# A change to a kernel

A Trainium2 kernel in Tile for eight cores. Each change is traced through the code before it is run; then its result is given, and at the end why.

## The inputs

From the reference program:

~~~python
kernel_name = 'mk_xattn_seq_d2_seqx_r4_5b1a90'
~~~

The reference program's inputs, by name, type and shape, before any split over the cores:

~~~text
x: bfloat16 [4, 1024, 320]
ctx_768: bfloat16 [4, 64, 192]
L0_xattn_Wq: bfloat16 [320, 320]
L0_xattn_Wk: bfloat16 [192, 320]
L0_xattn_Wv: bfloat16 [192, 320]
L0_xattn_Wo: bfloat16 [320, 320]
L0_xattn_bo: bfloat16 [320]
L1_xattn_Wq: bfloat16 [320, 320]
L1_xattn_Wk: bfloat16 [192, 320]
L1_xattn_Wv: bfloat16 [192, 320]
L1_xattn_Wq_ca: bfloat16 [4, 320]
L1_xattn_Wk_ca: bfloat16 [192, 320]
L1_xattn_Wv_ca: bfloat16 [192, 320]
L1_xattn_Wout: bfloat16 [320, 320]
L1_xattn_b_out: bfloat16 [320]
~~~

## The kernel

This version passes the check below. Lines that stand in the diff are not repeated here, as marked.

~~~python
import numpy as np
import ml_dtypes
import concourse.bass as bass
import concourse.tile as tile
from concourse import mybir
from concourse.libnrt import PhysicalAddress, logical_to_physical_core_id
from concourse.kernels.custom_comms.operand import get_peer_info
BF = mybir.dt.bfloat16
F32 = mybir.dt.float32
AF = mybir.ActivationFunctionType
ALU = mybir.AluOpType
AX = mybir.AxisListType
GROUPS = [list(range(8))]
CH = [(0, 120), (120, 120), (240, 80)]
QC = [(0, 128), (128, 128), (256, 64)]
def _peer(arm, dst):
    base = arm.logical - arm.logical % 8
    pa = PhysicalAddress.from_phys(logical_to_physical_core_id(base + dst, arm.node_id_4), node_id=arm.node_id_4)
    return get_peer_info(arm.pa, pa)
def _source(arm, src):
    base = arm.logical - arm.logical % 8
# ... lines 22 to 28 stand in the diff
    parts = {}
    parts["ident"] = np.eye(128)
    pr = np.arange(4)[None, :, None]
    c = np.arange(128)[None, None, :]
    pp = p[:, :, None]
    parts["mk0"] = ((pp // 32 == pr) & (((pp % 32) < 16) == (c < 64))).reshape(128, 512)
    h = np.arange(20)[None, :]
    parts["mv0"] = (p < 64) == (h % 2 == 0)
    c = np.arange(120)[None, :]
    parts["mk1"] = (p < 40) == (c < 60)
    parts["mk2"] = (p < 40) == (np.arange(2)[None, :] == 0)
    h = np.arange(8)[None, :]
    parts["mv1"] = (p < 60) == (h % 2 == 0)
    parts["mcq"] = (p // 40) == np.arange(3)[None, :]
    cc = np.arange(3)[None, :, None]
    hh = np.arange(8)[None, None, :]
    parts["mv2"] = ((cc * 3 + pp // 40) == hh).reshape(128, 24)
    t = np.arange(32)[None, :]
    parts["ob2"] = (p // 4) == (t // 4)
    off = {}
    cols = []
    o = 0
    for k, v in parts.items():
        v = np.asarray(v, np.float32)
        w = v.shape[1] + (v.shape[1] % 2)
        vv = np.zeros((128, w), np.float32)
        vv[:, : v.shape[1]] = v
        off[k] = (o, v.shape[1])
        o += w
        cols.append(vv)
    pack = np.concatenate(cols, 1).astype(bf)
    idx = np.linspace(0, 191, 1024).astype(np.int64)
    e = np.zeros((2, 97, 512), np.float32)
    for half in range(2):
        j = np.arange(97)[:, None] + 95 * half
        e[half] = j == idx[None, 512 * half : 512 * half + 512]
    return pack, off, e.astype(bf)
def kernel(tc, ins, outs):
    nc = tc.nc
    out = outs[0]
# ... lines 69 to 77 stand in the diff
    with ExitStack() as es:
        wp = es.enter_context(tc.tile_pool(name="wp", bufs=1))
# ... lines 80 to 326 stand in the diff
                    mm(ps[:, 1, 194:388], x1T[:, 1, ts_], cb[:, 1, 0, :], True, True)
                else:
# ... lines 329 to 338 stand in the diff
                            po2[w][:, h, :],
                            p2[:, hh, 97 * w : 97 * w + 97],
                            x1a[:, t, h, :],
# ... lines 342 to 351 stand in the diff
                rcv[:], send[:], remote_sem=sem_x, pid=pr.peer_pid, routing_id=pr.peer_routing_id,
# ... lines 353 to 428 stand in the diff
        ):
            r = arm.logical % 8
            if r == 0:
                inc = sum(_source(arm, q).peer_dma_mask.bit_count() for q in range(1, 8))
                for t in range(4):
                    cc.wait_inc(sem_t[t], inc, acquire=[gath[:, t]])
                    eng = nc.sync if t % 2 == 0 else nc.scalar
                    eng2 = nc.scalar if t % 2 == 0 else nc.sync
                    eng2.dma_start(out=out_f[t, :, 0], in_=res[:, t, :])
                    eng.dma_start(out=out_f[t, :, 1:8], in_=gath[:, t])
            else:
                pr = _peer(arm, 0)
                for t in range(4):
                    cc.remote_dma(
                        gath[:, t, r - 1, :], res[:, t, :], remote_sem=sem_t[t], pid=pr.peer_pid,
                        routing_id=pr.peer_routing_id, dma_engine_mask=pr.peer_dma_mask,
                    )
~~~

## The check

Each version is built for the chip and then run in the instruction-level simulator with its race detector on. The run must end, and the outputs must be finite and agree with the reference within bounds. A version can fail by a data race, a semaphore race, a deadlock, NaN or inf, wrong values, a read of memory that it has not written, or a refusal by the build. The simulator fills memory that was never written with NaN and refuses most reads of bytes that still belong to an earlier tile. Tile gives a tile its slot at its first write; tiles of one tag take their slots in the order in which the code first writes them, while other ready work may be reordered; a deadlock over slots is found when the kernel is built. The race detector takes semaphore waits and drains, with what follows from them, as order. Queue order serves between TensorE's matmuls and transposes, except in the row-tile case below; on another engine it does not order a compute instruction's write after an earlier compute instruction's read, whatever the distance. It also counts as data races, when nothing orders them, two engines on one PSUM bank and 32-partition quadrant, reads included; two matmuls from different row tiles of one tiling mode into one bank and quadrant; and two Pool instructions in which different Q7 cores both read or both write the same 16 partitions, the cores being counted from each operand's start partition. A wait on an engine's compute instruction covers its earlier compute instructions. Most reads of SBUF or PSUM bytes last written under another tensor's name are refused, padding included.

## Change 1, to the kernel above

~~~diff
--- before.py
+++ after.py
@@ -22,7 +22,10 @@
     pa = PhysicalAddress.from_phys(logical_to_physical_core_id(base + src, arm.node_id_4), node_id=arm.node_id_4)
     return get_peer_info(pa, arm.pa)
 def input_shard_spec():
-    return {}
+    return {
+        "x": (("core_a", "core_b"), "hbm", None),
+        "ctx_768": (("core_a", "core_b"), None, None),
+    }
 def _consts():
     bf = ml_dtypes.bfloat16
     p = np.arange(128)[:, None]
@@ -69,9 +72,6 @@
     pack, off, emat = _consts()
     pack_d = nc.inline_tensor(pack, name="cpack")
     e_d = nc.inline_tensor(emat.reshape(194, 512), name="emat")
-    pid = nc.partition_id()
-    half = pid % 2
-    b = pid // 2
     x_d = ins["x"].rearrange("b s h -> (b s) h")
     ctx_d = ins["ctx_768"].rearrange("b s h -> (b s) h")
     from contextlib import ExitStack
@@ -80,247 +80,285 @@
         sp = es.enter_context(tc.tile_pool(name="sp", bufs=1))
         rot = es.enter_context(tc.tile_pool(name="rot", bufs=3))
         psS = es.enter_context(tc.tile_pool(name="psS", bufs=2, space=bass.MemoryType.PSUM))
-        psO = es.enter_context(tc.tile_pool(name="psO", bufs=4, space=bass.MemoryType.PSUM))
-        def w320(name, eng):
+        psA = es.enter_context(tc.tile_pool(name="psA", bufs=2, space=bass.MemoryType.PSUM))
+        psT = es.enter_context(tc.tile_pool(name="psT", bufs=2, space=bass.MemoryType.PSUM))
+        def S(shape, dt=F32):
+            return psS.tile(shape, dt, name="ps", tag="ps")
+        def A(shape, dt=F32):
+            return psA.tile(shape, dt, name="pa", tag="pa")
+        def T(shape, dt=F32):
+            return psT.tile(shape, dt, name="pt", tag="pt")
+        def mm(o, l, r, start, stop):
+            nc.tensor.matmul(o, l, r, start=start, stop=stop)
+        V, G, ACT, PE = nc.vector, nc.gpsimd, nc.scalar, nc.tensor
+        warm = wp.tile([128, 256], BF, name="warm")
+        V.memset(warm[:], 0.0)
+        xr = wp.tile([128, 4, 320], BF, name="xr")
+        x_v = x_d.rearrange("(t p) h -> p t h", p=128)
+        ctx2 = wp.tile([128, 192], BF, name="ctx2")
+        cst = wp.tile([128, pack.shape[1]], BF, name="cst")
+        def w320(name, eng, eng2=None):
             t = wp.tile([120, 3, 320], BF, name="w_" + name)
             d = ins[name]
             eng.dma_start(out=t[:, 0:2, :], in_=d[0:240, :].rearrange("(k p) n -> p k n", p=120))
-            eng.dma_start(out=t[0:80, 2, :], in_=d[240:320, :])
+            (eng2 or eng).dma_start(out=t[0:80, 2, :], in_=d[240:320, :])
             return t
         def w192(name, eng):
             t = wp.tile([96, 2, 320], BF, name="w_" + name)
             eng.dma_start(out=t[:], in_=ins[name].rearrange("(k p) n -> p k n", p=96))
             return t
-        cst = wp.tile([128, pack.shape[1]], BF, name="cst")
-        nc.gpsimd.dma_start(out=cst[:], in_=pack_d[:, :])
-        def C(k, rows=128):
-            o, n = off[k]
-            return cst[0:rows, o : o + n]
-        ident = C("ident")
-        xr = wp.tile([128, 4, 320], BF, name="xr")
-        nc.sync.dma_start(out=xr[:], in_=x_d[bass.ds(pid * 512, 512), :].rearrange("(t p) h -> p t h", p=128))
-        ctx2 = wp.tile([128, 192], BF, name="ctx2")
-        for d in range(2):
-            nc.scalar.dma_start(out=ctx2[64 * d : 64 * d + 64, :], in_=ctx_d[bass.ds(b * 64, 64), :])
-        wk0 = w192("L0_xattn_Wk", nc.scalar)
-        wq0 = w320("L0_xattn_Wq", nc.sync)
-        wv0 = w192("L0_xattn_Wv", nc.scalar)
+        NA = off["mv0"][0]
+        ACT.dma_start(out=ctx2[0:64, :], in_=ctx_d[:, :])
+        nc.sync.dma_start(out=ctx2[64:128, :], in_=ctx_d[:, :])
+        ACT.dma_start(out=cst[:, 0:NA], in_=pack_d[:, 0:NA])
+        nc.sync.dma_start(out=xr[:, 0:2, :], in_=x_v[:, 0:2, :])
+        wk0 = w192("L0_xattn_Wk", ACT)
+        wq0 = w320("L0_xattn_Wq", nc.sync, ACT)
+        wv0 = w192("L0_xattn_Wv", nc.sync)
+        nc.sync.dma_start(out=xr[:, 2:4, :], in_=x_v[:, 2:4, :])
+        G.dma_start(out=cst[:, NA:], in_=pack_d[:, NA:])
         wo0 = w320("L0_xattn_Wo", nc.sync)
         bo0 = wp.tile([1, 320], BF, name="bo0")
         nc.sync.dma_start(out=bo0[:], in_=ins["L0_xattn_bo"].rearrange("(o h) -> o h", o=1))
+        wk1 = w192("L1_xattn_Wk", G)
+        wq1 = w320("L1_xattn_Wq", G)
+        wqca = wp.tile([4, 320], BF, name="wqca")
+        G.dma_start(out=wqca[:], in_=ins["L1_xattn_Wq_ca"][:, :])
+        pid = G.partition_id()
+        half = pid % 2
         caX = wp.tile([4, 194], BF, name="caX")
-        nc.gpsimd.dma_start(out=caX[:, 0:97], in_=ctx_d[bass.ds(b * 64 + 60, 4), bass.ds(half * 95, 97)])
-        nc.gpsimd.dma_start(out=caX[:, 97:194], in_=ctx_d[bass.ds(b * 64 + 60, 4), bass.ds(95 - half * 95, 97)])
-        wqca = wp.tile([4, 320], BF, name="wqca")
-        nc.gpsimd.dma_start(out=wqca[:], in_=ins["L1_xattn_Wq_ca"][:, :])
-        wk1 = w192("L1_xattn_Wk", nc.gpsimd)
-        wq1 = w320("L1_xattn_Wq", nc.gpsimd)
-        wv1 = w192("L1_xattn_Wv", nc.gpsimd)
-        wkca = w192("L1_xattn_Wk_ca", nc.gpsimd)
-        wvca = w192("L1_xattn_Wv_ca", nc.gpsimd)
-        wout = w320("L1_xattn_Wout", nc.gpsimd)
+        G.dma_start(out=caX[:, 0:97], in_=ctx_d[60:64, bass.ds(half * 95, 97)])
+        G.dma_start(out=caX[:, 97:194], in_=ctx_d[60:64, bass.ds(95 - half * 95, 97)])
+        wkca = w192("L1_xattn_Wk_ca", nc.sync)
+        wv1 = w192("L1_xattn_Wv", nc.sync)
+        wvca = w192("L1_xattn_Wv_ca", nc.sync)
+        wout = w320("L1_xattn_Wout", nc.sync)
         bout = wp.tile([97, 320], BF, name="bout")
-        nc.gpsimd.dma_start(out=bout[:], in_=ins["L1_xattn_b_out"].rearrange("(o h) -> o h", o=1).to_broadcast([97, 320]))
+        nc.sync.dma_start(out=bout[:], in_=ins["L1_xattn_b_out"].rearrange("(o h) -> o h", o=1).to_broadcast([97, 320]))
         emt = wp.tile([97, 512], BF, name="emt")
-        nc.gpsimd.dma_start(out=emt[:], in_=e_d[bass.ds(half * 97, 97), :])
-        ones1 = wp.tile([1, 128], BF, name="ones1")
-        nc.vector.memset(ones1[:], 1.0)
-        x1a = sp.tile([128, 4, 8, 41], BF, name="x1a")
-        x1c = sp.tile([128, 4, 320], BF, name="x1c")
-        nc.gpsimd.memset(x1a[:, :, :, 40:41], 1.0)
-        vb0 = sp.tile([128, 20, 17], BF, name="vb0")
-        vb1 = sp.tile([120, 8, 41], BF, name="vb1")
-        nc.gpsimd.tensor_copy(out=vb0[:, :, 16:17], in_=C("mv0").unsqueeze(2))
-        nc.gpsimd.tensor_copy(out=vb1[:, :, 40:41], in_=C("mv1", 120).unsqueeze(2))
+        G.dma_start(out=emt[:], in_=e_d[bass.ds(half * 97, 97), :])
         rcv = sp.tile([97, 328], F32, name="rcv")
         gath = sp.tile([128, 4, 7, 320], BF, name="gath")
         res = sp.tile([128, 4, 320], BF, name="res")
         cc = es.enter_context(tc.collective(replica_groups=GROUPS, shared_outs=[rcv[:], gath[:]], sems=5))
         sem_x, sem_t = cc.sems[0], cc.sems[1:5]
-        def mm(o, l, r, start, stop):
-            nc.tensor.matmul(o, l, r, start=start, stop=stop)
+        def C(k, rows=128):
+            o, n = off[k]
+            return cst[0:rows, o : o + n]
+        ident = C("ident")
+        ones1 = wp.tile([1, 128], BF, name="ones1")
+        V.memset(ones1[:], 1.0)
+        wex = wp.tile([1, 2], F32, name="wex")
+        ACT.activation(wex[:], ones1[:, 0:2], AF.Exp)
+        x1a = sp.tile([128, 4, 8, 41], BF, name="x1a")
+        x1c = sp.tile([128, 4, 320], BF, name="x1c")
+        V.memset(x1a[:, :, :, 40:41], 1.0)
+        vb0 = sp.tile([128, 20, 17], BF, name="vb0")
+        vb1 = sp.tile([120, 8, 41], BF, name="vb1")
+        G.tensor_copy(out=vb0[:, :, 16:17], in_=C("mv0").unsqueeze(2))
+        G.tensor_copy(out=vb1[:, :, 40:41], in_=C("mv1", 120).unsqueeze(2))
+        pw = A([128, 256])
+        for _ in range(14):
+            mm(pw[:], warm[:, 0:128], warm[:], True, True)
         ctxT = sp.tile([96, 2, 128], BF, name="ctxT")
-        pt = psO.tile([96, 2, 128], BF, name="po", tag="po")
+        pt = T([96, 2, 128], BF)
         for k in range(2):
-            nc.tensor.transpose(pt[:, k, :], ctx2[:, 96 * k : 96 * k + 96], ident)
-        nc.vector.tensor_copy(out=ctxT[:], in_=pt[:])
+            PE.transpose(pt[:, k, :], ctx2[:, 96 * k : 96 * k + 96], ident)
+        V.tensor_copy(out=ctxT[:], in_=pt[:])
         ctxE = sp.tile([96, 2, 120], BF, name="ctxE")
-        nc.gpsimd.tensor_copy(
+        G.tensor_copy(
             out=ctxE[:].rearrange("p k (d s) -> p k d s", d=2),
             in_=ctxT[:].rearrange("p k (d s) -> p k d s", d=2)[:, :, :, 0:60],
         )
         kbz = []
+        pk = T([128, 3, 128])
         for ci, (m0, m) in enumerate(QC):
-            pk = psO.tile([128, 128], F32, name="po", tag="po")
             for k in range(2):
-                mm(pk[0:m, :], wk0[:, k, m0 : m0 + m], ctxT[:, k, :], k == 0, k == 1)
-            ks = rot.tile([128, 128], BF, name="ks")
-            nc.scalar.copy(ks[0:m, :], pk[0:m, :])
+                mm(pk[0:m, ci, :], wk0[:, k, m0 : m0 + m], ctxT[:, k, :], k == 0, k == 1)
+        for ci, (m0, m) in enumerate(QC):
             npair = m // 32
             kz = sp.tile([128, npair, 128], BF, name=f"kbz{ci}")
-            nc.vector.tensor_tensor(
+            V.tensor_tensor(
                 out=kz[0:m],
-                in0=ks[0:m, :].unsqueeze(1).to_broadcast([m, npair, 128]),
+                in0=pk[0:m, ci, :].unsqueeze(1).to_broadcast([m, npair, 128]),
                 in1=C("mk0", m).rearrange("p (a c) -> p a c", a=4)[:, 0:npair, :],
                 op=ALU.mult,
             )
             kbz.append(kz)
         xT = sp.tile([120, 3, 512], BF, name="xT")
         qT = [sp.tile([128, 512], BF, name=f"qT{ci}") for ci in range(3)]
-        pv = psO.tile([128, 320], F32, name="po", tag="po")
+        def xq(hf):
+            cs = slice(256 * hf, 256 * hf + 256)
+            for ci, (c0, cn) in enumerate(CH):
+                pt = (A if hf == 0 else T)([120, 256], BF)
+                for tt in range(2):
+                    PE.transpose(pt[0:cn, 128 * tt : 128 * tt + 128], xr[:, 2 * hf + tt, c0 : c0 + cn], ident)
+                if hf == 0:
+                    ACT.copy(xT[0:cn, ci, cs], pt[0:cn, :])
+                else:
+                    V.tensor_copy(out=xT[0:cn, ci, cs], in_=pt[0:cn, :])
+            for ci, (m0, m) in enumerate(QC):
+                pq = (A if hf == 0 else T)([128, 256])
+                for k, (c0, cn) in enumerate(CH):
+                    mm(pq[0:m, :], wq0[0:cn, k, m0 : m0 + m], xT[0:cn, k, cs], k == 0, k == 2)
+                if hf == 0:
+                    ACT.copy(qT[ci][0:m, cs], pq[0:m, :])
+                else:
+                    V.tensor_copy(out=qT[ci][0:m, cs], in_=pq[0:m, :])
+        xq(0)
+        pv = T([128, 320])
         for k in range(2):
             mm(pv[:], ctxT[:, k, :], wv0[:, k, :], k == 0, k == 1)
-        nc.vector.tensor_tensor(
+        V.tensor_tensor(
             out=vb0[:, :, 0:16],
             in0=pv[:].rearrange("p (h d) -> p h d", d=16),
             in1=C("mv0").unsqueeze(2).to_broadcast([128, 20, 16]),
             op=ALU.mult,
         )
-        for hf in range(2):
+        kv = sp.tile([80, 4, 128], BF, name="kv")
+        wqT = sp.tile([80, 4, 320], BF, name="wqT")
+        ak = sp.tile([120, 3, 4, 128], BF, name="ak")
+        wk2 = sp.tile([120, 3, 32], BF, name="wk2")
+        v2b = sp.tile([120, 3, 8, 4], BF, name="v2b")
+        v2w = sp.tile([32, 320], BF, name="v2w")
+        cb = sp.tile([120, 3, 3, 194], BF, name="cb")
+        def pre_cb(ci):
+            c0, cn = CH[ci]
+            pk = T([120, 194])
+            mm(pk[0:cn, :], wqca[:, c0 : c0 + cn], caX[:], True, True)
+            nh = cn // 40
+            V.tensor_tensor(
+                out=cb[0:cn, ci, 0:nh, :],
+                in0=pk[0:cn, :].unsqueeze(1).to_broadcast([cn, nh, 194]),
+                in1=C("mcq", cn)[:, 0:nh].unsqueeze(2).to_broadcast([cn, nh, 194]),
+                op=ALU.mult,
+            )
+        def pre_k():
+            pk = T([80, 4, 128])
+            for j in range(4):
+                for k in range(2):
+                    mm(pk[:, j, 0:120], wk1[:, k, 80 * j : 80 * j + 80], ctxE[:, k, :], k == 0, k == 1)
+                for k in range(2):
+                    mm(pk[:, j, 120:124], wkca[:, k, 80 * j : 80 * j + 80], ctxT[:, k, 60:64], k == 0, k == 1)
+            V.tensor_tensor(
+                out=kv[:, :, 0:120], in0=pk[:, :, 0:120], in1=C("mk1", 80).unsqueeze(1).to_broadcast([80, 4, 120]), op=ALU.mult
+            )
+            V.tensor_tensor(
+                out=kv[:, :, 120:128].rearrange("p j (a t) -> p j a t", a=2),
+                in0=pk[:, :, 120:124].unsqueeze(2).to_broadcast([80, 4, 2, 4]),
+                in1=C("mk2", 80).unsqueeze(1).unsqueeze(3).to_broadcast([80, 4, 2, 4]),
+                op=ALU.mult,
+            )
+        def pre_wqT(jj):
+            pt = T([80, 2, 320], BF)
+            for j2 in range(2):
+                j = 2 * jj + j2
+                for c0, cn in CH:
+                    PE.transpose(
+                        pt[:, j2, c0 : c0 + cn], wq1[0:cn, c0 // 120, 80 * j : 80 * j + 80], ident[0:cn, 0:cn]
+                    )
+            V.tensor_copy(out=wqT[:, 2 * jj : 2 * jj + 2, :], in_=pt[:])
+        def pre_ak(ci):
+            c0, cn = CH[ci]
+            pa = T([120, 4, 128])
+            for j in range(4):
+                mm(pa[0:cn, j, :], wqT[:, j, c0 : c0 + cn], kv[:, j, :], True, True)
+            V.tensor_copy(out=ak[0:cn, ci], in_=pa[0:cn])
+            G.tensor_copy(out=wk2[0:cn, ci, :].rearrange("p (j t) -> p j t", j=4), in_=ak[0:cn, ci, :, 120:128])
+        def pre_v1():
+            pv = T([120, 320])
+            for k in range(2):
+                mm(pv[:], ctxE[:, k, :], wv1[:, k, :], k == 0, k == 1)
+            V.tensor_tensor(
+                out=vb1[:, :, 0:40],
+                in0=pv[:].rearrange("p (h d) -> p h d", d=40),
+                in1=C("mv1", 120).unsqueeze(2).to_broadcast([120, 8, 40]),
+                op=ALU.mult,
+            )
+        def pre_v2():
+            pk = T([120, 3, 4])
+            for ci, (c0, cn) in enumerate(CH):
+                for k in range(2):
+                    mm(pk[0:cn, ci, :], wvca[:, k, c0 : c0 + cn], ctxT[:, k, 60:64], k == 0, k == 1)
+            for ci, (c0, cn) in enumerate(CH):
+                V.tensor_tensor(
+                    out=v2b[0:cn, ci],
+                    in0=pk[0:cn, ci, :].unsqueeze(1).to_broadcast([cn, 8, 4]),
+                    in1=C("mv2", cn).rearrange("p (c h) -> p c h", c=3)[:, ci, :].unsqueeze(2).to_broadcast([cn, 8, 4]),
+                    op=ALU.mult,
+                )
+        def pre_v2w():
+            pv = T([32, 320])
+            for k, (c0, cn) in enumerate(CH):
+                mm(pv[:], v2b[0:cn, k].rearrange("p h t -> p (h t)"), wout[0:cn, k, :], k == 0, k == 2)
+            V.tensor_copy(out=v2w[:], in_=pv[:])
+        pieces = [
+            lambda: xq(1),
+            lambda: pre_cb(0),
+            lambda: pre_cb(1),
+            lambda: pre_cb(2),
+            lambda: pre_wqT(0),
+            lambda: pre_wqT(1),
+            lambda: pre_k(),
+            lambda: pre_ak(0),
+            lambda: pre_ak(1),
+            lambda: pre_ak(2),
+            lambda: pre_v1(),
+            lambda: pre_v2(),
+            lambda: pre_v2w(),
+        ]
+        def run(n):
+            for _ in range(min(n, len(pieces))):
+                pieces.pop(0)()
+        x1T = sp.tile([120, 3, 512], BF, name="x1T")
+        def l0_main(hf, fill):
             cs = slice(256 * hf, 256 * hf + 256)
-            for ci, (c0, cn) in enumerate(CH):
-                pt = psO.tile([120, 256], BF, name="po", tag="po")
-                for tt in range(2):
-                    nc.tensor.transpose(pt[0:cn, 128 * tt : 128 * tt + 128], xr[:, 2 * hf + tt, c0 : c0 + cn], ident)
-                if ci % 2 == 0:
-                    nc.vector.tensor_copy(out=xT[0:cn, ci, cs], in_=pt[0:cn, :])
-                else:
-                    nc.scalar.copy(xT[0:cn, ci, cs], pt[0:cn, :])
-            for ci, (m0, m) in enumerate(QC):
-                pq = psO.tile([128, 256], F32, name="po", tag="po")
-                for k, (c0, cn) in enumerate(CH):
-                    mm(pq[0:m, :], wq0[0:cn, k, m0 : m0 + m], xT[0:cn, k, cs], k == 0, k == 2)
-                nc.vector.tensor_copy(out=qT[ci][0:m, cs], in_=pq[0:m, :])
-        x1T = sp.tile([120, 3, 512], BF, name="x1T")
-        for hf in range(2):
-            cs = slice(256 * hf, 256 * hf + 256)
-            po = [psO.tile([128, 20, 17], F32, name="po", tag="po") for _ in range(2)]
+            po = [A([128, 20, 17]) for _ in range(2)]
             for ci, (m0, m) in enumerate(QC):
                 npair = m // 32
-                ps = psS.tile([128, 4, 256], F32, name="ps", tag="ps")
+                ps = S([128, 4, 256])
                 for r in range(npair):
                     mm(ps[:, r, :], kbz[ci][0:m, r, :], qT[ci][0:m, cs], True, True)
                 p0 = rot.tile([128, 4, 256], BF, name="p0")
-                nc.scalar.activation(p0[:, 0:npair, :], ps[:, 0:npair, :], AF.Exp, scale=0.25)
+                ACT.activation(p0[:, 0:npair, :], ps[:, 0:npair, :], AF.Exp, scale=0.25)
                 for r in range(npair):
                     h = 2 * (4 * ci + r)
                     for tt in range(2):
                         mm(po[tt][:, h : h + 2, :], p0[:, r, 128 * tt : 128 * tt + 128], vb0[:, h : h + 2, :], True, True)
+                run(fill[ci])
+            return po
+        def l0_tail(hf, po):
             for tt in range(2):
                 t = 2 * hf + tt
                 r0 = rot.tile([128, 20, 1], F32, name="r0")
-                nc.vector.reciprocal(r0[:], po[tt][:, :, 16:17])
+                V.reciprocal(r0[:], po[tt][:, :, 16:17])
                 on = rot.tile([128, 320], BF, name="on")
-                nc.vector.tensor_tensor(
+                V.tensor_tensor(
                     out=on[:].rearrange("p (h d) -> p h d", d=16),
                     in0=po[tt][:, :, 0:16],
                     in1=r0[:].to_broadcast([128, 20, 16]),
                     op=ALU.mult,
                 )
-                pt = psO.tile([120, 3, 128], BF, name="po", tag="po")
+                pt = T([120, 3, 128], BF)
                 for ci, (c0, cn) in enumerate(CH):
-                    nc.tensor.transpose(pt[0:cn, ci, :], on[:, c0 : c0 + cn], ident)
+                    PE.transpose(pt[0:cn, ci, :], on[:, c0 : c0 + cn], ident)
                 onT = rot.tile([120, 3, 128], BF, name="onT")
-                nc.vector.tensor_copy(out=onT[:, 0:2, :], in_=pt[:, 0:2, :])
-                nc.scalar.copy(onT[0:80, 2, :], pt[0:80, 2, :])
-                px = psO.tile([128, 320], F32, name="po", tag="po")
+                V.tensor_copy(out=onT[:], in_=pt[:])
+                px = T([128, 320])
                 for k, (c0, cn) in enumerate(CH):
                     mm(px[:], onT[0:cn, k, :], wo0[0:cn, k, :], k == 0, False)
                 mm(px[:], ones1[:], bo0[:], False, True)
-                nc.vector.tensor_tensor(out=x1c[:, t, :], in0=px[:], in1=xr[:, t, :], op=ALU.add)
-                nc.gpsimd.tensor_copy(out=x1a[:, t, :, 0:40], in_=x1c[:, t, :].rearrange("p (h d) -> p h d", d=40))
-                pt = psO.tile([120, 3, 128], BF, name="po", tag="po")
+                V.tensor_tensor(out=x1c[:, t, :], in0=px[:], in1=xr[:, t, :], op=ALU.add)
+                G.tensor_copy(out=x1a[:, t, :, 0:40], in_=x1c[:, t, :].rearrange("p (h d) -> p h d", d=40))
+                pt = T([120, 3, 128], BF)
                 for ci, (c0, cn) in enumerate(CH):
-                    nc.tensor.transpose(pt[0:cn, ci, :], x1c[:, t, c0 : c0 + cn], ident)
-                ts_ = slice(128 * t, 128 * t + 128)
-                nc.vector.tensor_copy(out=x1T[:, 0:2, ts_], in_=pt[:, 0:2, :])
-                nc.scalar.copy(x1T[0:80, 2, ts_], pt[0:80, 2, :])
-        kv = sp.tile([80, 4, 128], BF, name="kv")
-        pk = psO.tile([80, 4, 128], F32, name="po", tag="po")
-        for j in range(4):
-            for k in range(2):
-                mm(
-                    pk[:, j, 0:120],
-                    wk1[:, k, 80 * j : 80 * j + 80],
-                    ctxE[:, k, :],
-                    k == 0,
-                    k == 1,
-                )
-        nc.vector.tensor_tensor(
-            out=kv[:, :, 0:120], in0=pk[:, :, 0:120], in1=C("mk1", 80).unsqueeze(1).to_broadcast([80, 4, 120]), op=ALU.mult
-        )
-        pk = psO.tile([80, 4, 4], F32, name="po", tag="po")
-        for j in range(4):
-            for k in range(2):
-                mm(pk[:, j, :], wkca[:, k, 80 * j : 80 * j + 80], ctxT[:, k, 60:64], k == 0, k == 1)
-        nc.vector.tensor_tensor(
-            out=kv[:, :, 120:128].rearrange("p j (a t) -> p j a t", a=2),
-            in0=pk[:].unsqueeze(2).to_broadcast([80, 4, 2, 4]),
-            in1=C("mk2", 80).unsqueeze(1).unsqueeze(3).to_broadcast([80, 4, 2, 4]),
-            op=ALU.mult,
-        )
-        wqT = sp.tile([80, 4, 320], BF, name="wqT")
-        for jj in range(2):
-            pt = psO.tile([80, 2, 320], BF, name="po", tag="po")
-            for j2 in range(2):
-                j = 2 * jj + j2
-                for c0, cn in CH:
-                    nc.tensor.transpose(
-                        pt[:, j2, c0 : c0 + cn], wq1[0:cn, c0 // 120, 80 * j : 80 * j + 80], ident[0:cn, 0:cn]
-                    )
-            nc.vector.tensor_copy(out=wqT[:, 2 * jj : 2 * jj + 2, :], in_=pt[:])
-        ak = sp.tile([120, 3, 4, 128], BF, name="ak")
-        for ci, (c0, cn) in enumerate(CH):
-            pa = psO.tile([120, 4, 128], F32, name="po", tag="po")
-            for j in range(4):
-                mm(pa[0:cn, j, :], wqT[:, j, c0 : c0 + cn], kv[:, j, :], True, True)
-            nc.vector.tensor_copy(out=ak[0:cn, ci], in_=pa[0:cn])
-        wk2 = sp.tile([120, 3, 32], BF, name="wk2")
-        for ci, (c0, cn) in enumerate(CH):
-            nc.gpsimd.tensor_copy(out=wk2[0:cn, ci, :].rearrange("p (j t) -> p j t", j=4), in_=ak[0:cn, ci, :, 120:128])
-        pv = psO.tile([120, 320], F32, name="po", tag="po")
-        for k in range(2):
-            mm(pv[:], ctxE[:, k, :], wv1[:, k, :], k == 0, k == 1)
-        nc.vector.tensor_tensor(
-            out=vb1[:, :, 0:40],
-            in0=pv[:].rearrange("p (h d) -> p h d", d=40),
-            in1=C("mv1", 120).unsqueeze(2).to_broadcast([120, 8, 40]),
-            op=ALU.mult,
-        )
-        pk = psO.tile([120, 3, 4], F32, name="po", tag="po")
-        for ci, (c0, cn) in enumerate(CH):
-            for k in range(2):
-                mm(pk[0:cn, ci, :], wvca[:, k, c0 : c0 + cn], ctxT[:, k, 60:64], k == 0, k == 1)
-        v2b = sp.tile([120, 3, 8, 4], BF, name="v2b")
-        for ci, (c0, cn) in enumerate(CH):
-            nc.vector.tensor_tensor(
-                out=v2b[0:cn, ci],
-                in0=pk[0:cn, ci, :].unsqueeze(1).to_broadcast([cn, 8, 4]),
-                in1=C("mv2", cn).rearrange("p (c h) -> p c h", c=3)[:, ci, :].unsqueeze(2).to_broadcast([cn, 8, 4]),
-                op=ALU.mult,
-            )
-        pv = psO.tile([32, 320], F32, name="po", tag="po")
-        for k, (c0, cn) in enumerate(CH):
-            mm(pv[:], v2b[0:cn, k].rearrange("p h t -> p (h t)"), wout[0:cn, k, :], k == 0, k == 2)
-        v2w = sp.tile([32, 320], BF, name="v2w")
-        nc.vector.tensor_copy(out=v2w[:], in_=pv[:])
-        cb = sp.tile([120, 3, 3, 194], BF, name="cb")
-        for ci, (c0, cn) in enumerate(CH):
-            pk = psO.tile([120, 194], F32, name="po", tag="po")
-            mm(pk[0:cn, :], wqca[:, c0 : c0 + cn], caX[:], True, True)
-            nh = cn // 40
-            nc.vector.tensor_tensor(
-                out=cb[0:cn, ci, 0:nh, :],
-                in0=pk[0:cn, :].unsqueeze(1).to_broadcast([cn, nh, 194]),
-                in1=C("mcq", cn)[:, 0:nh].unsqueeze(2).to_broadcast([cn, nh, 194]),
-                op=ALU.mult,
-            )
+                    PE.transpose(pt[0:cn, ci, :], x1c[:, t, c0 : c0 + cn], ident)
+                V.tensor_copy(out=x1T[:, :, 128 * t : 128 * t + 128], in_=pt[:])
         sc1 = float(40 ** -0.5)
-        po2 = [psO.tile([97, 8, 41], F32, name="po", tag="po") for _ in range(2)]
-        for t in range(4):
+        def ca1(t):
             ts_ = slice(128 * t, 128 * t + 128)
             for g in range(2):
-                ps = psS.tile([128, 2, 512], F32, name="ps", tag="ps")
+                ps = S([128, 2, 512])
                 if g == 0:
                     mm(ps[:, 0, 0:388], x1T[:, 0, ts_], cb[:, 0, 0:2, :], True, True)
                     mm(ps[:, 1, 0:194], x1T[:, 0, ts_], cb[:, 0, 2, :], True, True)
@@ -329,10 +367,8 @@
                     mm(ps[:, 0, 0:388], x1T[:, 1, ts_], cb[:, 1, 1:3, :], True, True)
                     mm(ps[:, 1, 0:388], x1T[0:80, 2, ts_], cb[0:80, 2, 0:2, :], True, True)
                 p2 = rot.tile([128, 4, 194], BF, name="p2")
-                nc.scalar.activation(
-                    p2[:].rearrange("p (a c) q -> p a (c q)", a=2), ps[:, :, 0:388], AF.Exp, scale=sc1
-                )
-                for w in range(2):
+                ACT.activation(p2[:].rearrange("p (a c) q -> p a (c q)", a=2), ps[:, :, 0:388], AF.Exp, scale=sc1)
+                for w in (1, 0):
                     for hh in range(4):
                         h = 4 * g + hh
                         mm(
@@ -342,10 +378,20 @@
                             t == 0 and h == 0,
                             t == 3 and h == 7,
                         )
+        po = l0_main(0, [1, 0, 0])
+        run(3)
+        l0_tail(0, po)
+        po = l0_main(1, [0, 0, 0])
+        run(2)
+        l0_tail(1, po)
+        run(20)
+        po2 = [A([97, 8, 41]) for _ in range(2)]
+        for t in range(4):
+            ca1(t)
         mine = sp.tile([97, 328], F32, name="mine")
         send = sp.tile([97, 328], F32, name="send")
-        nc.vector.tensor_copy(out=send[:], in_=po2[1][:].rearrange("p h d -> p (h d)"))
-        nc.vector.tensor_copy(out=mine[:], in_=po2[0][:].rearrange("p h d -> p (h d)"))
+        V.tensor_copy(out=send[:], in_=po2[1][:].rearrange("p h d -> p (h d)"))
+        V.tensor_copy(out=mine[:], in_=po2[0][:].rearrange("p h d -> p (h d)"))
         for arm in tc.SwitchCoreId([mybir.EngineType.Pool], n=128):
             pr = _peer(arm, (arm.logical % 8) ^ 1)
             cc.remote_dma(
@@ -353,76 +399,75 @@
                 dma_engine_mask=pr.peer_dma_mask,
             )
             cc.wait_inc(sem_x, _source(arm, (arm.logical % 8) ^ 1).peer_dma_mask.bit_count(), acquire=[rcv[:]])
-        hsn = [sp.tile([128, 320], BF, name=f"hsn{t}") for t in range(4)]
         hsT = sp.tile([120, 3, 512], BF, name="hsT")
         for hf in range(2):
             cs = slice(256 * hf, 256 * hf + 256)
-            ps = psS.tile([128, 4, 256], F32, name="ps", tag="ps")
+            ps = S([128, 4, 256])
             for j in range(4):
                 for k, (c0, cn) in enumerate(CH):
                     mm(ps[0:120, j, :], ak[0:cn, k, j, 0:120], x1T[0:cn, k, cs], k == 0, k == 2)
             p1 = rot.tile([120, 4, 256], BF, name="p1")
-            nc.scalar.activation(p1[:], ps[0:120], AF.Exp, scale=sc1)
+            ACT.activation(p1[:], ps[0:120], AF.Exp, scale=sc1)
             for tt in range(2):
                 t = 2 * hf + tt
-                po = psO.tile([128, 8, 41], F32, name="po", tag="po")
+                po = T([128, 8, 41])
                 for j in range(4):
                     mm(po[:, 2 * j : 2 * j + 2, :], p1[:, j, 128 * tt : 128 * tt + 128], vb1[:, 2 * j : 2 * j + 2, :], True, True)
                 r0 = rot.tile([128, 8, 1], F32, name="r1")
-                nc.vector.reciprocal(r0[:], po[:, :, 40:41])
-                nc.vector.tensor_tensor(
-                    out=hsn[t][:].rearrange("p (h d) -> p h d", d=40),
+                V.reciprocal(r0[:], po[:, :, 40:41])
+                hsn = rot.tile([128, 320], BF, name="hsn")
+                V.tensor_tensor(
+                    out=hsn[:].rearrange("p (h d) -> p h d", d=40),
                     in0=po[:, :, 0:40],
                     in1=r0[:].to_broadcast([128, 8, 40]),
                     op=ALU.mult,
                 )
-                pt = psO.tile([120, 3, 128], BF, name="po", tag="po")
+                pt = T([120, 3, 128], BF)
                 for ci, (c0, cn) in enumerate(CH):
-                    nc.tensor.transpose(pt[0:cn, ci, :], hsn[t][:, c0 : c0 + cn], ident)
-                ts_ = slice(128 * t, 128 * t + 128)
-                nc.vector.tensor_copy(out=hsT[:, 0:2, ts_], in_=pt[:, 0:2, :])
-                nc.scalar.copy(hsT[0:80, 2, ts_], pt[0:80, 2, :])
+                    PE.transpose(pt[0:cn, ci, :], hsn[:, c0 : c0 + cn], ident)
+                ACT.copy(hsT[:, :, 128 * t : 128 * t + 128], pt[:])
         tot = sp.tile([97, 8, 41], F32, name="tot")
-        nc.vector.tensor_tensor(
-            out=tot[:].rearrange("p h d -> p (h d)"),
-            in0=mine[:],
-            in1=rcv[:],
-            op=ALU.add,
-        )
+        V.tensor_tensor(out=tot[:].rearrange("p h d -> p (h d)"), in0=mine[:], in1=rcv[:], op=ALU.add)
         r2 = sp.tile([97, 8, 1], F32, name="r2")
-        nc.vector.reciprocal(r2[:], tot[:, :, 40:41])
+        V.reciprocal(r2[:], tot[:, :, 40:41])
         can = sp.tile([97, 320], BF, name="can")
-        nc.vector.tensor_tensor(
+        V.tensor_tensor(
             out=can[:].rearrange("p (h d) -> p h d", d=40), in0=tot[:, :, 0:40], in1=r2[:].to_broadcast([97, 8, 40]), op=ALU.mult
         )
-        pt = psO.tile([120, 3, 98], BF, name="po", tag="po")
+        pt = A([120, 3, 98], BF)
         for ci, (c0, cn) in enumerate(CH):
-            nc.tensor.transpose(pt[0:cn, ci, 0:97], can[:, c0 : c0 + cn], ident[0:97, 0:97])
+            PE.transpose(pt[0:cn, ci, 0:97], can[:, c0 : c0 + cn], ident[0:97, 0:97])
         caT = sp.tile([120, 3, 98], BF, name="caT")
-        nc.vector.tensor_copy(out=caT[:, 0:2, 0:97], in_=pt[:, 0:2, 0:97])
-        nc.scalar.copy(caT[0:80, 2, 0:97], pt[0:80, 2, 0:97])
-        ps3 = psO.tile([32, 97], F32, name="po", tag="po")
+        V.tensor_copy(out=caT[:, :, 0:97], in_=pt[:, :, 0:97])
+        ps3 = A([32, 97])
         for k, (c0, cn) in enumerate(CH):
             mm(ps3[:], wk2[0:cn, k, :], caT[0:cn, k, 0:97], k == 0, k == 2)
         p3 = sp.tile([32, 97], BF, name="p3")
-        nc.scalar.activation(p3[:], ps3[:], AF.Exp, scale=sc1)
-        pd3 = psO.tile([32, 97], F32, name="po", tag="po")
+        ACT.activation(p3[:], ps3[:], AF.Exp, scale=sc1)
+        pd3 = A([32, 97])
         mm(pd3[:], C("ob2", 32), p3[:], True, True)
         r3 = sp.tile([32, 97], F32, name="r3")
-        nc.vector.reciprocal(r3[:], pd3[:])
+        V.reciprocal(r3[:], pd3[:])
         p3n = sp.tile([32, 97], BF, name="p3n")
-        nc.vector.tensor_tensor(out=p3n[:], in0=p3[:], in1=r3[:], op=ALU.mult)
-        py = psO.tile([97, 320], F32, name="po", tag="po")
+        V.tensor_tensor(out=p3n[:], in0=p3[:], in1=r3[:], op=ALU.mult)
+        py = A([97, 320])
         mm(py[:], p3n[:], v2w[:], True, True)
         yca = sp.tile([97, 320], BF, name="yca")
-        nc.vector.tensor_tensor(out=yca[:], in0=py[:], in1=bout[:], op=ALU.add)
+        V.tensor_tensor(out=yca[:], in0=py[:], in1=bout[:], op=ALU.add)
+        pfs = []
         for t in range(4):
             ts_ = slice(128 * t, 128 * t + 128)
-            pf = psO.tile([128, 320], F32, name="po", tag="po")
+            pf = S([128, 2, 512])[:, 0, 0:320] if t < 2 else T([128, 320])[:]
             for k, (c0, cn) in enumerate(CH):
-                mm(pf[:], hsT[0:cn, k, ts_], wout[0:cn, k, :], k == 0, False)
-            mm(pf[:], emt[:, ts_], yca[:], False, True)
-            nc.vector.tensor_tensor(out=res[:, t, :], in0=pf[:], in1=x1c[:, t, :], op=ALU.add)
+                mm(pf, hsT[0:cn, k, ts_], wout[0:cn, k, :], k == 0, False)
+            mm(pf, ident, x1c[:, t, :], False, False)
+            pfs.append(pf)
+        for t in range(4):
+            mm(pfs[t], emt[:, 128 * t : 128 * t + 128], yca[:], False, True)
+            if t % 2 == 0:
+                V.tensor_copy(out=res[:, t, :], in_=pfs[t])
+            else:
+                ACT.copy(res[:, t, :], pfs[t])
         out_f = out.rearrange("b s h -> (b s) h").rearrange("(r t p) h -> t p r h", r=8, p=128)
         for arm in tc.SwitchCoreId(
             [mybir.EngineType.Pool, mybir.EngineType.SP, mybir.EngineType.Activation], n=128
~~~

### Trace

1. Hunks in order.
- `input_shard_spec`: x and ctx_768 arrive as per-core shards.
- Head of `kernel`: `pid`, `half` and `b` are removed; `pid` and `half` return later through `G.partition_id()`.
- Pools: `psO` (4 bufs) becomes `psA` and `psT` (2 each); `psS` stays. New tiles are `warm`, `wex` and the PSUM tile `pw`. The DMAs are spread differently over the queues, and `cst` and `xr` are each loaded in two parts.
- Layer 0: `ks` is gone, `pk` becomes `[128, 3, 128]`, and `xq`, the `pre_*` pieces, `l0_main` and `l0_tail` appear. The copies into `onT` and `x1T` become one instruction each.
- `ca1`: `w in (1, 0)`.
- After the exchange: `hsn` rotates, `hsT` and `caT` are copied whole, and the residual goes through an identity matmul into `pfs`.

2. Banks. `S([128, 4, 256])` in F32 is 4096 B, two banks; two buffers make four. `A` and `T` tiles must fit one bank each: the largest are `T([80, 4, 128])` at 2048 B and `T([120, 4, 128])` at 2048 B. The total is 4 + 2 + 2 = 8 banks, the whole of PSUM and no more.

3. Sharded inputs. Formerly core `pid` read rows `pid * 512` of x and rows `(pid // 2) * 64` of ctx. With local shards, `x_d` must have 512 rows and `ctx_d` 64, which `x_v[:, 0:2, :]`, `ctx_d[:, :]` and `ctx_d[60:64, ...]` use. The mesh behind the axis names is not printed; nothing visible contradicts the mapping.

4. Does the two-part `cst` leave a column unwritten? `NA = off["mv0"][0]`, and the parts are `0:NA` and `NA:`. `ident` and `mk0` precede `mv0` in the dictionary, so they lie in the first part; together the DMAs cover every column. `xr[:, 0:2]` and `xr[:, 2:4]` cover all four row blocks. `ctx2` gets 0:64 and 64:128.

5. Operand rules. `kz` takes `pk` from PSUM and `mk0` from SBUF, so it has one PSUM tensor input. For ci=2, m=64, and the read `pk[0:64, 2, :]` matches the write. `V.tensor_copy(out=res..., in_=pfs[t])` and the ACT copy read PSUM, which both engines may do. No `G` instruction has a PSUM operand: `ctxE`, `wk2`, `vb0`, `vb1` and `x1a` are all filled from SBUF.

6. Slots of `A`. First `pw`, then the six tiles of `xq(0)`, each read out at once. `l0_main(0)` takes both for `po`; during it `run(1)` calls `xq(1)`, which uses `T`, so no third `A` is wanted. `l0_tail(0)` reads both before `l0_main(1)` needs two more. `po2` takes two and is read into `send` and `mine`; the later `A` tiles follow. No cycle shows.

7. Slots of `T`. `pfs` keeps two `S` and two `T` tiles until `yca` exists. `yca` needs `pt`, `ps3`, `pd3` and `py`, all `A`. So the four held tiles do not block their own release.

8. Accumulation. `po2[w]` starts with `t == 0 and h == 0` and closes with `t == 3 and h == 7`; each w has its own bank, so the one clear serves all eight columns groups, and reversing w changes nothing. In `pfs` the first matmul has start for k=0, then identity, then `emt` with stop; each pf has its own bank. In `pk` of `pre_k` the groups run one after another, each finished before the next start; clearing bits leaves finished data. The same holds for `pk` over the three ci in the kbz block.

9. Now the merged copies. `CH` ends in `(240, 80)`. In `l0_tail`, `pt = T([120, 3, 128], BF)` is filled by `PE.transpose(pt[0:cn, ci, :], on[:, c0 : c0 + cn], ident)`: ci=0 writes partitions 0..119, ci=1 writes 0..119, ci=2 writes only 0..79. Then `V.tensor_copy(out=onT[:], in_=pt[:])` reads all of 120 × 3 × 128. Are `pt[80:120, 2, :]` written under this tile by anyone? The removed lines read `pt[:, 0:2, :]` and `pt[0:80, 2, :]`, exactly the written parts. No memset or other write to `pt` stands between the transposes and the copy.

10. Could the transpose itself fill the rest of the quadrant? Partitions 80..95 share quadrant 64..95 with written ones. The Trainium skill's PSUM page states that inactive partitions of a written quadrant keep their data untouched, only bits being affected. Partitions 96..119 are in a quadrant the third transpose does not reach at all. So those 40 × 128 elements keep what was there.

11. What was there? The bytes are 512..767 of a `T` bank. In code order before the first `l0_tail(0)` tile come `pt` (ctxT), `pk`, `pv`, six tiles of `xq(1)` and three of `pre_cb` (from `run(3)`): twelve tiles, so the next takes slot 0 if slots alternate. In that slot `pre_cb(1)` wrote 120 partitions × 776 B, covering bytes 512..767 of partitions 80..119 under its own tile. If slot 1 were taken, `pre_cb(0)` had written those bytes, also on 120 partitions. Either way they belong to an earlier tile.

12. Does harmlessness downstream rescue it? The matmul uses `onT[0:cn, k, :]`, so rows 80..119 of chunk 2 are never consumed, and values would be right. The check, however, refuses the read itself, at the copy.

13. Other places with the same form: `V.tensor_copy(out=x1T[:, :, ...], in_=pt[:])`, `ACT.copy(hsT[:, :, ...], pt[:])` and `V.tensor_copy(out=caT[:, :, 0:97], in_=pt[:, :, 0:97])`, each after a transpose limited to 80 rows. By contrast `xq` reads `pt[0:cn, :]`, `pre_ak` reads `pa[0:cn]`, and `pre_wqT` fills all 80 rows of 320 columns, so these read only written bytes.

14. Weighing. The read in `l0_tail(0)` happens on every core and every schedule, ahead of the exchange and the outputs. No build rule, cycle or earlier bad read was found before it. The forecast is a refused read of PSUM bytes still held by an earlier tile, at the copy into `onT`.

Verdict before the run: it reads memory that it has not written, or goes out of bounds (chance of passing: 4 in 100).

### Result

The version read memory that it had not written, or went out of bounds.

~~~text
concourse.bass_interp.WorkerFailure: Worker process crashed during simulation: 1 (exit code 1), 2 (exit code 1), 3 (exit code 1), 4 (exit code 1), 5 (exit code 1), 6 (exit code 1), 7 (exit code 1), 8 (exit code 1)
Worker 1 raised RuntimeError: Attempt to read data for psum tensor pt_336 (id: 25) accessed memory that's potentially conflicting with
- pt_326 (line 90, id: 23)
(The other workers' errors are in this exception's `raised`, and on stderr.)
~~~

## Trying a fix

Steps 9 to 12 found this fault. The message's psum tensor pt_336 (id: 25) is a `T` tile read whole; pt_326 (line 90, id: 23) is the earlier tile still holding the unwritten bytes. Step 13's three like copies need the same bound, 80 rows for chunk 2.

~~~diff
--- before.py
+++ after.py
@@ -344,5 +344,6 @@
                     PE.transpose(pt[0:cn, ci, :], on[:, c0 : c0 + cn], ident)
                 onT = rot.tile([120, 3, 128], BF, name="onT")
-                V.tensor_copy(out=onT[:], in_=pt[:])
+                V.tensor_copy(out=onT[:, 0:2, :], in_=pt[:, 0:2, :])
+                V.tensor_copy(out=onT[0:80, 2, :], in_=pt[0:80, 2, :])
                 px = T([128, 320])
                 for k, (c0, cn) in enumerate(CH):
@@ -354,5 +355,6 @@
                 for ci, (c0, cn) in enumerate(CH):
                     PE.transpose(pt[0:cn, ci, :], x1c[:, t, c0 : c0 + cn], ident)
-                V.tensor_copy(out=x1T[:, :, 128 * t : 128 * t + 128], in_=pt[:])
+                V.tensor_copy(out=x1T[:, 0:2, 128 * t : 128 * t + 128], in_=pt[:, 0:2, :])
+                V.tensor_copy(out=x1T[0:80, 2, 128 * t : 128 * t + 128], in_=pt[0:80, 2, :])
         sc1 = float(40 ** -0.5)
         def ca1(t):
@@ -426,5 +428,6 @@
                 for ci, (c0, cn) in enumerate(CH):
                     PE.transpose(pt[0:cn, ci, :], hsn[:, c0 : c0 + cn], ident)
-                ACT.copy(hsT[:, :, 128 * t : 128 * t + 128], pt[:])
+                ACT.copy(hsT[:, 0:2, 128 * t : 128 * t + 128], pt[:, 0:2, :])
+                ACT.copy(hsT[0:80, 2, 128 * t : 128 * t + 128], pt[0:80, 2, :])
         tot = sp.tile([97, 8, 41], F32, name="tot")
         V.tensor_tensor(out=tot[:].rearrange("p h d -> p (h d)"), in0=mine[:], in1=rcv[:], op=ALU.add)
@@ -439,5 +442,6 @@
             PE.transpose(pt[0:cn, ci, 0:97], can[:, c0 : c0 + cn], ident[0:97, 0:97])
         caT = sp.tile([120, 3, 98], BF, name="caT")
-        V.tensor_copy(out=caT[:, :, 0:97], in_=pt[:, :, 0:97])
+        V.tensor_copy(out=caT[:, 0:2, 0:97], in_=pt[:, 0:2, 0:97])
+        V.tensor_copy(out=caT[0:80, 2, 0:97], in_=pt[0:80, 2, 0:97])
         ps3 = A([32, 97])
         for k, (c0, cn) in enumerate(CH):
~~~

Each copy now reads exactly what the transposes wrote, and the matmuls take only `0:cn` of every chunk, so the unfilled rows of `onT`, `x1T`, `hsT` and `caT` are never read. Both copies of a pair stay on one engine, and no tile or slot is added. The remaining risk is a second fault behind the first: a race around the exchange or wrong values from the sharded inputs. Neither shows in the printed code. Chance of passing: 86 in 100.

The patched version passed the check.

The run confirms that bounding the copies to the written rows ends the refused read, and that no second fault lay behind it in this check; the patched version was not run on a chip. The patch cures the fault. It gives up the single-instruction form of four copies, into `onT`, `x1T`, `hsT` and `caT`, and keeps the rest of the change. Only the four edits together were tested, so none is proven alone.

## Why change 1 failed

The deciding rule is the one stated in the check: most reads of bytes that still belong to an earlier tile are refused, the copy into `onT` among them, whether or not the values are used later. Before the change the copies were bounded by `pt[:, 0:2, :]` and `pt[0:80, 2, :]` (with columns `0:97` for `caT`), which are the parts that the transposes write.

By the code only the checker objects: the matmuls consume `onT[0:cn, k, :]`, `x1T[0:80, 2, ts_]` and likewise `cn` rows elsewhere, so the stale rows reach no result. A chip run of the failing version: not run.

The trace in hindsight. Steps 9 and 11 decided the case and hold: step 9 set the 80 written partitions against the 120 read, and step 11 named the earlier holder. The recount gives twelve `T` tiles before this one, with `pre_cb(1)` as the eleventh, so the slot alternation assumed there fits the ids 23 and 25.

Step 13's further copies had the same form, but the failing run stopped before it reached them. The patched version mends them as well.

Step 3 rested on a mesh mapping that is not printed. The failing run stopped before any output; the patched version keeps the sharding, and its outputs agree with the reference, which supports the mapping. Its pass also bears out steps 6 and 7, which found no cycle over the slots.

To carry over. When a change widens a read of a tile, for example by merging copies, compare the bytes written under that tile, partitions and columns alike, with those that are read, including bytes whose values nothing later uses. Here a short last chunk left an earlier tile's bytes in the reused slot.
